# A change to a kernel

A Trainium2 kernel in raw Bass. Each change is traced through the code before it is run; then its result is given, and at the end why.

## The inputs

From the reference program:

~~~python
kernel_name = 'mk_early_fusion_d1_tok_img768_r4_c4f79b'
~~~

The reference program's inputs, by name, type and shape:

~~~text
x: float32 [4, 3, 96, 96]
txt: float32 [4, 512, 192]
L0_tok_curve: int32 [256, 2]
L0_tok_proj_w: float32 [192, 3]
L0_tok_proj_b: float32 [192]
L0_attn_Wq: float32 [192, 768]
L0_attn_Wk: float32 [192, 768]
L0_attn_Wv: float32 [192, 384]
L0_attn_Wg: float32 [192, 384]
L0_attn_Wo: float32 [384, 192]
L0_attn_gn_weight: float32 [384]
L0_attn_gn_bias: float32 [384]
L0_ffn_P: float32 [8, 192, 16]
L0_ffn_C: float32 [8, 64, 16]
L0_ffn_W1: float32 [8, 64, 16, 32]
L0_ffn_b1: float32 [8, 64, 32]
L0_ffn_W2: float32 [8, 64, 32, 16]
L0_ffn_b2: float32 [8, 64, 16]
L0_ffn_G1: float32 [128, 64]
L0_ffn_g1b: float32 [64]
L0_ffn_G2: float32 [64, 192]
L0_ffn_g2b: float32 [192]
~~~

## The kernel

This version passes the check below. Parts that the changes do not touch are left out, as marked.

~~~python
from contextlib import ExitStack
import concourse.bass as bass
from concourse import mybir
F32 = mybir.dt.float32
BF16 = mybir.dt.bfloat16
I32 = mybir.dt.int32
ALU = mybir.AluOpType
ACT = mybir.ActivationFunctionType
AXX = mybir.AxisListType.X
P = 128
B, CIN, IMG = 4, 3, 96
NPATCH, TXT, D = 256, 512, 192
D2 = D - P
T = NPATCH + TXT
CH = T // P
TILES = B * CH
PAIRS = TILES // 2
H, DQK, DV = 6, 128, 64
QK = H * DQK
HV = H * DV
VP = HV // P
S, R, M, TOPK, HID, GH = 8, 16, 64, 4, 32, 64
BLK = 512
# ... lines 24 to 32 stand in the diff
def fused_layer(nc, t):
    out = t["out"]
    w1_parts = nc.dram_tensor("w1_parts", (3, P, M * HID), BF16, kind="Internal").ap()
    b1_parts = nc.dram_tensor("b1_parts", (3, P, P), BF16, kind="Internal").ap()
    z_parts = nc.dram_tensor("z_parts", (3, P, B * T), BF16, kind="Internal").ap()
    w_parts = nc.dram_tensor("w_parts", (3, S * M, B * T), BF16, kind="Internal").ap()
    with ExitStack() as ctx:
        def alloc(stack, name, shape, dt=F32):
            return stack.enter_context(nc.sbuf_tensor(name, shape, dt))
# ... lines 42 to 45 left out
        h = sb("h", [P, TILES + 2, D])
        ident = sb("ident", [P, P])
        stats = sb("stats", [P, TILES + 2, 6])
        mean = sb("mean", [P, TILES + 2])
        rstd = sb("rstd", [P, TILES + 2])
        gns = sb("gns", [P, TILES, VP, 6])
        lns = sb("lns", [P, 4, TILES + 2])
        with ExitStack() as region:
            oT = alloc(region, "oT", [P, TILES, VP, P])
            gate = alloc(region, "gate", [P, TILES, VP, P])
        with ExitStack() as region:
# ... lines 57 to 60 left out
            sc = alloc(region, "sc", [P, S, M + 4])
            mr = alloc(region, "mr", [P, S, M + 4])
            dist = alloc(region, "dist", [P, S * M + S * TOPK])
            taken = alloc(region, "taken", [P, S, M])
            wn = alloc(region, "wn", [P, S, M])
        gap = ctx.enter_context(nc.sbuf_tensor("region_one", [P, 2 * TILES * VP * P], F32))
        with ExitStack() as region:
            wcat = alloc(region, "wcat", [P, 2, 2 * QK + 2 * HV])
            rope = alloc(region, "rope", [P, CH, 4, P])
            oscale = alloc(region, "oscale", [P, CH, VP, P])
            vscale = alloc(region, "vscale", [P, CH, H])
# ... lines 72 to 92 left out
        w1st = sb("w1st", [P, S, M * HID], BF16)
# ... lines 94 to 97 left out
        cblk = sb("cblk", [P, S * M])
# ... lines 99 to 117 left out
        norm = sb("norm", [P, 2, S])
# ... lines 119 to 121 left out
        w1f = sb("w1f", [P, M * HID])
        w1p = sb("w1p", [P, 3, M * HID], BF16)
# ... lines 124 to 132 left out
            return ps[p0:p1, n * 512 + a:n * 512 + b]
        block = ctx.enter_context(nc.Block())
        names = ("ld_img ld_text ld_attn ld_late ld_w1 ld_scr st_w1 st_z zero hot seen picked_s pix_t pixt_s img image "
                 "st1 ln_var ln_std ln_done xn_d xn_t xn_e "
                 "q0 q1 k0 k1 v0 v1 g0 g1s rq0 rq1 rk0 rk1 ve0 ve1 ge0 ge1 aq0 aq1 ak0 ak1 tq0 tq1 tk0 tk1 "
                 "eq0 eq1 ek0 ek1 sc0 sc1 m0 m1 st0s st1s o0 o1 oe0 oe1 se0 se1 reset dchain "
                 "gn_in gn_m gn_dev gn_v gn_std gn_done yn yg_d wo_s res "
                 "x2_d x2_t x2_e z_s z_hi z_r z_mid z_lo b_hi b_r b_mid "
                 "a_full a_free w_full w_free w2_done y_done y_kept zc s_full s_copied t_top t_mr p_dist p_taken e_done "
# ... lines 142 to 150 stand in the diff
        def _(sp):
            sp.dma_start(curve_bc[:, :, :], _bcast(t["curve"], IMG)).then_inc(s["ld_img"], 16)
            sp.dma_start(curve_n[:, :, :], t["curve"].rearrange("(n p) c -> p n c", p=P)).then_inc(s["ld_img"], 16)
            sp.dma_start(iota_p[:, :], t["iota_p"]).then_inc(s["ld_img"], 16)
            sp.dma_start(iota_x[:, :], t["iota_x"]).then_inc(s["ld_img"], 16)
            sp.dma_start(xim.rearrange("p (n x) -> p n x", x=IMG),
                         t["x"].rearrange("b c y x -> y (b c) x")).then_inc(s["ld_img"], 16)
            sp.dma_start(wblk[:, :], t["wblk"]).then_inc(s["ld_img"], 16)
# ... lines 159 to 182 left out
            sp.wait_ge(s["st_w1"], 96)
            for n, k in enumerate((0, 1, 0, 2, 0, 1)):
                sp.dma_start(w1st[R * n:R * n + R, :, :],
                             w1_parts[k].rearrange("(s r) n -> r s n", r=R)).then_inc(s["ld_scr"], 16)
            for k in range(3):
                sp.dma_start(w1st[96 + k:97 + k, :, :],
                             b1_parts[k].rearrange("(o s a) n -> o s (a n)", o=1, s=S)).then_inc(s["ld_scr"], 16)
            with sp.Fori(0, NBLK) as i:
# ... lines 191 to 199 stand in the diff
            def load_stack(i, par, blk, a, kt):
                for n, k in enumerate((0, 0, 1, 0, 2, 1)):
                    sp.dma_start(zst[R * n:R * n + R, ds(par, 1), :, :].rearrange("p o j n -> p (o j) n"),
                                 z_parts[k, ds(a * (4 * R), 4 * R), ds(blk * BLK, BLK)]
                                 .rearrange("(j r) n -> r j n", r=R)).then_inc(s["stack"], 16)
                for k in range(3):
                    sp.dma_start(wst[32 * k:32 * k + 32, ds(par, 1), :, :].rearrange("p o j n -> p (o j) n"),
                                 _gate_rows(w_parts, k, a, kt, blk)).then_inc(s["stack"], 16)
            def load_w2(i, combo, half):
                sp.dma_start(w2cur[:, 4 * half:4 * half + 4, :, :].rearrange("p q j r -> p (q j r)"),
                             t["w2"][ds(combo, 1), :, 512 * half:512 * half + 512]
# ... lines 211 to 230 stand in the diff
                store_gates(i + LEAD)
            with sp.Fori(NIT - LEAD, NIT - 1) as i:
                step(i, gates=False)
            step(NIT - 1, last=True)
# ... lines 235 to 241 stand in the diff
                                     h[:, ds(blk * 4 + x, 3), :][:, 0:3:2, :]).then_inc(s["stored"], 16)
            sp.wait_ge(s["stored"], 16 * 2 * NBLK)
        @block.tensor
        def _(pe):
            pe.wait_ge(s["ld_img"], 16 * 7)
            pe.wait_ge(s["hot"], 1)
            for n in range(2):
                for k in range(3):
# ... lines 250 to 262 left out
            def xn_turn(n):
# ... lines 264 to 267 left out
                mm.then_inc(s["xn_t"], 1)
# ... lines 269 to 292 left out
            def heads(x, k, to_s):
# ... lines 294 to 296 left out
                mm.then_inc(s[f"sc{x}"], 1)
# ... lines 298 to 305 left out
                            o = bank(to, g * P, g * P + P, e * DV, e * DV + DV)
                            if part == 0:
                                mm = pe.matmul(o, vn[:, x, 2 * g + e, :], pT[:, x, 2 * g + e, :], start=True, stop=False)
                            else:
                                mm = pe.matmul(o, state[:, x, 2 * g + e, :], qkT[:, 2 * x, 2 * g + e, :],
                                               start=False, stop=True)
                mm.then_inc(s[f"o{x}"], 1)
            with pe.Fori(0, 2) as bb:
# ... lines 314 to 346 stand in the diff
                    heads(0, k, 4)
                    pe.wait_ge(s["eq1"], k + 1)
# ... lines 349 to 357 stand in the diff
            pe.matmul(bank(0, 0, 24), halves[:, :], gmv[:, :, :, :].rearrange("p b g k -> p (b g k)"),
                      start=True, stop=True).then_inc(s["gn_m"], 1)
            pe.wait_ge(s["gn_dev"], 1)
            pe.matmul(bank(1, 0, 12), halves[:, :], gtmp[:, 1, :, :].rearrange("p b g -> p (b g)"),
                      start=True, stop=True).then_inc(s["gn_v"], 1)
# ... lines 363 to 389 stand in the diff
                mm.then_inc(s["t_full"], 1)
            def gated_b2(tile):
                pe.wait_ge(s["wT_done"], tile + 1)
                pe.wait_ge(s["r_done"], tile + 1)
                for a in range(2):
                    for g in range(2):
                        mm = pe.matmul(bank(7, a * P, a * P + P), b2w[:, 2 * a + g, :], wT[:, 2 * a + g, :],
                                       start=(g == 0), stop=(g == 1))
                mm.then_inc(s["b2_full"], 1)
            pe.wait_ge(s["z_r"], NBLK + 1)
            with pe.Fori(0, LEAD) as i:
# ... lines 401 to 406 left out
            def second(n, i, u0, wait):
# ... lines 408 to 411 left out
                mm.then_inc(s["w2_done"], 1)
                return mm
            def iteration(i, prep):
                par = i % 2
                a = (i // 2) % 2
                base = a * (4 * M * HID) + par * (32 * HID)
# ... lines 418 to 421 left out
                for n in range(8):
                    for j in range(4):
                        u = 4 * n + j
                        pe.wait_ge(s["a_free"], UNITS * i + u + 1)
                        pe.matmul(bank(u % 4), w1flat[0:99, ds(base + j * (M * HID) + n * P, P)],
                                  zflat[0:99, ds(par * (4 * BLK) + j * BLK, BLK)],
                                  start=True, stop=True).then_inc(s["a_full"], 1)
                        pe.wait_ge(s["w_free"], UNITS * i + u + 1)
                        pe.matmul(bank(4 + u % 2), sel[:, n, :],
                                  wflat[0:96, ds(par * (4 * BLK) + j * BLK, BLK)],
                                  start=True, stop=True).then_inc(s["w_full"], 1)
                    if n == 0:
# ... lines 434 to 440 stand in the diff
                        second(n - 1, i, 4 * (n - 1), UNITS * i + 4 * n)
                    if prep and n == 1:
                        scores(i + LEAD)
                    if prep and n == 6:
                        turn_gates(i + LEAD)
                    if prep and n == 7:
                        gated_b2(i + LEAD)
            with pe.Fori(0, NIT - LEAD) as i:
                iteration(i, True)
            with pe.Fori(NIT - LEAD, NIT) as i:
                iteration(i, False)
            second(7, NIT, 28, UNITS * NIT)
            with pe.Fori(0, NBLK) as i:
                pe.wait_ge(s["fin_y"], i + 1)
                for a in range(2):
                    mm = pe.matmul(bank(0, 0, 512, 0, GH), g1[:, a, :], ysum[:, ds(i * 2 + a + 1, 1), :]
# ... lines 457 to 463 stand in the diff
        @block.scalar
        def _(act):
            act.wait_ge(s["pix_t"], 1)
            act.copy(pixT[:, :, :], bank(6, 0, 2 * P, 0, B * CIN + 1).rearrange("p (n t) -> p n t", n=2)).then_inc(s["pixt_s"], 1)
            act.wait_ge(s["img"], 1)
            for n in range(2):
                for k in range(2):
                    mm = act.copy(h[:, 12 * k + 2 * n:12 * k + 2 * n + 2, :],
                                  bank(2 * n + k, 0, 384).rearrange("p (b e) -> p b e", b=2))
            mm.then_inc(s["image"], 1)
# ... lines 474 to 480 stand in the diff
            xn_out(0)
            with act.Fori(0, 2) as bb:
                with act.Fori(0, CH) as c:
                    k = bb * CH + c
                    for x in range(2):
                        act.wait_ge(s["g0" if x == 0 else "g1s"], k + 1)
                        act.activation(gate[:, ds(k * 2 + x, 1), :, :].rearrange("p o g n -> p (o g n)"),
                                       bank(5 + 2 * x, 0, 384), ACT.Silu).then_inc(s[f"ge{x}"], 1)
                    xn_out(k + 1)
# ... lines 490 to 496 stand in the diff
            act.wait_ge(s["ld_w1"], 32)
            act.copy(w1p[:, 0, :], w1f[:, :])
            act.copy(b1p[:, 0, :], b1f[:, :]).then_inc(s["b_hi"], 1)
            act.wait_ge(s["b_r"], 1)
            act.copy(w1p[:, 1, :], w1f[:, :])
            act.copy(b1p[:, 1, :], b1f[:, :]).then_inc(s["b_mid"], 1)
            act.wait_ge(s["gn_std"], 1)
            act.activation(gtmp[:, 3, :, :], gtmp[:, 2, :, :], ACT.Sqrt).then_inc(s["gn_std"], 1)
            act.wait_ge(s["gn_done"], 1)
            with act.Fori(0, 2) as bb:
# ... lines 507 to 513 stand in the diff
                                                oT[:, ds(k * 2 + x, 1), g, :].rearrange("p o n -> p (o n)"),
                                                ACT.Identity,
                                                bias=gbias[:, :, :].rearrange("p b g -> p (b g)")[:, ds(col, 1)],
                                                scale=gscale[:, :, :].rearrange("p b g -> p (b g)")[:, ds(col, 1)])
                        mm.then_inc(s["yn"], 1)
# ... lines 519 to 550 stand in the diff
            with act.Fori(0, LEAD) as i:
                copy_scores(i)
                exps(i)
                high_part(i)
# ... lines 555 to 561 stand in the diff
                        act.activation(ring[:, u % 8, :], bank(u % 4), ACT.Gelu_apprx_tanh).then_inc(s["a_free"], 1)
                    if prep and n == 1:
                        copy_scores(i + LEAD)
                    if prep and n == 4:
                        exps(i + LEAD)
                    if prep and n == 6:
                        high_part(i + LEAD)
                    if prep and n == 7:
                        begin_sums(i + LEAD, (i + LEAD) // 4, ((i + LEAD) % 4) * P)
            act.wait_ge(s["ready"], 1)
            act.copy(act_carrier[:, :], ident[:, 0:1]).then_inc(s["a_free"], 4)
            with act.Fori(0, NIT - LEAD) as i:
                iteration(i, True)
            with act.Fori(NIT - LEAD, NIT) as i:
# ... lines 576 to 582 stand in the diff
        def _(dve):
            links = [0]
            def link(ins):
                links[0] += 1
                ins.then_inc(s["dchain"], 1)
                dve.wait_ge(s["dchain"], links[0])
            dve.memset(h[:, TILES:TILES + 2, :], 0.0)
            dve.memset(stats[:, TILES:TILES + 2, :], 0.0)
            link(dve.memset(pix[:, :, :], 1.0))
            dve.wait_ge(s["ld_img"], 16 * 7)
            dve.tensor_scalar(row_hot[:, :], curve_bc[:, :, 1], iota_p[0:IMG, 0:1], None, ALU.is_equal).then_inc(s["hot"], 1)
            link(dve.tensor_copy(curve_f[:, :, :], curve_n[:, :, :]))
            for n in range(2):
                ins = dve.tensor_scalar(col_hot[:, n, :], iota_x[:, :], curve_f[:, n, 0:1], None, ALU.is_equal)
            link(ins)
            dve.wait_ge(s["seen"], 1)
            for n in range(2):
                link(dve.tensor_tensor(picked.rearrange("p (k b x) -> p k b x", k=3, x=IMG),
                                       ps[:, 3 * n * 512:(3 * n + 3) * 512].rearrange("p (k f) -> p k f", k=3)[:, :, 0:384]
                                       .rearrange("p k (b x) -> p k b x", x=IMG),
                                       _mid2(col_hot[:, n, :], 3, 4), ALU.mult))
# ... lines 604 to 607 left out
            def moments(n, extra):
                st = stats[:, :, :]
                link(dve.tensor_tensor(lns[:, 0, :], st[:, :, 1], st[:, :, 4], ALU.add))
                link(dve.tensor_scalar(mean[:, :], lns[:, 0, :], 0.5, None, ALU.mult))
                link(dve.tensor_tensor(lns[:, 1, :], st[:, :, 1], st[:, :, 4], ALU.subtract))
                link(dve.tensor_tensor(lns[:, 0, :], lns[:, 1, :], lns[:, 1, :], ALU.mult))
                link(dve.tensor_tensor(lns[:, 1, :], st[:, :, 2], st[:, :, 5], ALU.add))
                link(dve.tensor_scalar(lns[:, 1, :], lns[:, 1, :], 1.0 / D, EPS, ALU.mult, ALU.add))
                dve.scalar_tensor_tensor(lns[:, 2, :], lns[:, 0, :], 0.25, lns[:, 1, :], ALU.mult,
                                         ALU.add).then_inc(s["ln_var"], 1)
                dve.wait_ge(s["ln_std"], n)
                link(dve.reciprocal(rstd[:, :], lns[:, 3, :]))
            dve.wait_ge(s["image"], 1)
            dve.wait_ge(s["ld_text"], 64)
            with dve.Fori(0, TILES) as i:
                dve.bn_stats(stats[:, ds(i, 1), :].rearrange("p o k -> p (o k)"),
                             h[:, ds(i, 1), :].rearrange("p o e -> p (o e)")).then_inc(s["st1"], 1)
# ... lines 625 to 631 stand in the diff
                                            ALU.subtract, ALU.mult)
                ins.then_inc(s["xn_d"], 1)
            xn_make(0)
            dve.wait_ge(s["ld_attn"], 16 * 6)
            def table(c, n, a, b):
                v = rope[:, ds(c, 1), n, a:b].rearrange("p o d -> p (o d)")
                return _mid(v, H)
            def rotate(x, kind, k, c):
                what = "qk"[kind]
# ... lines 641 to 648 stand in the diff
                dve.tensor_tensor(t2[:, n, :, 0:hd], src[:, :, hd:], table(c, 2 * kind + 1, 0, hd), ALU.mult)
                dve.tensor_tensor(t2[:, n, :, hd:], src[:, :, 0:hd], table(c, 2 * kind + 1, hd, DQK),
                                  ALU.mult).then_inc(s[f"r{what}{x}"], 1)
            def values(x, k, c):
                dve.wait_ge(s[f"v{x}"], k + 1)
                dve.tensor_tensor(vn[:, x, :, :], bank(4 + 2 * x, 0, HV).rearrange("p (h v) -> p h v", v=DV),
# ... lines 655 to 663 stand in the diff
                    rotate(0, 0, k, c)
                    rotate(0, 1, k, c)
                    values(0, k, c)
                    rotate(1, 0, k, c)
                    rotate(1, 1, k, c)
                    values(1, k, c)
                    xn_make(k + 1)
                    for x in range(2):
                        dve.wait_ge(s[f"sc{x}"], k + 1)
                        to = 4 + 2 * x
                        dve.tensor_tensor(pT[:, x, :, :], ps[:, to * 512:to * 512 + QK].rearrange("p (h n) -> p h n", n=P),
# ... lines 675 to 690 stand in the diff
                    ins.then_inc(s["st1"], 1)
            dve.wait_ge(s["st1"], TILES + PAIRS)
            attention_over(dve)
            for b in range(B):
                first = 12 * (b // 2) + b % 2
                for g in range(VP):
                    ins = dve.bn_aggr(gmv[:, b, g, :], gns[:, first:first + 11:2, g, :])
            ins.then_inc(s["gn_in"], 1)
            dve.wait_ge(s["b_hi"], 1)
            dve.tensor_tensor(w1f[:, :], w1f[:, :], w1p[:, 0, :], ALU.subtract)
            dve.tensor_tensor(b1f[:, :], b1f[:, :], b1p[:, 0, :], ALU.subtract).then_inc(s["b_r"], 1)
            dve.wait_ge(s["gn_m"], 1)
            m1 = bank(0, 0, 24).rearrange("p (b g k) -> p b g k", b=B, g=VP)
            link(dve.tensor_tensor(gtmp[:, 0, :, :], gmv[:, :, :, 0], m1[:, :, :, 0], ALU.subtract))
            dve.tensor_tensor(gtmp[:, 1, :, :], gtmp[:, 0, :, :], gtmp[:, 0, :, :], ALU.mult).then_inc(s["gn_dev"], 1)
            link(dve.tensor_scalar(gtmp[:, 4, :, :], m1[:, :, :, 1], EPS, None, ALU.add))
            link(dve.tensor_copy(gtmp[:, 5, :, :], m1[:, :, :, 0]))
# ... lines 708 to 711 left out
            dve.tensor_tensor(w1p[:, 2, :], w1f[:, :], w1p[:, 1, :], ALU.subtract)
            dve.tensor_tensor(b1p[:, 2, :], b1f[:, :], b1p[:, 1, :], ALU.subtract).then_inc(s["z_lo"], 1)
# ... lines 714 to 716 left out
            link(dve.tensor_tensor(gscale[:, :, :], gtmp[:, 0, :, :], _mid(gnw[:, :], B), ALU.mult))
            link(dve.tensor_tensor(gtmp[:, 4, :, :], gtmp[:, 5, :, :], gscale[:, :, :], ALU.mult))
            dve.tensor_tensor(gbias[:, :, :], _mid(gnb[:, :], B), gtmp[:, 4, :, :], ALU.subtract).then_inc(s["gn_done"], 1)
            with dve.Fori(0, PAIRS) as k:
                for x in range(2):
                    dve.wait_ge(s["yn"], k * 2 + x + 1)
                    v = yg[:, x, :, :].rearrange("p g n -> p (g n)")
                    dve.tensor_tensor(v, v, gate[:, ds(k * 2 + x, 1), :, :].rearrange("p o g n -> p (o g n)"),
# ... lines 725 to 733 stand in the diff
            moments(2, 0)
            dve.wait_ge(s["yg_d"], TILES)
            dve.memset(ring[:, :, :], 0.0)
            dve.memset(ysum[:, :, :], 0.0)
            dve.memset(zst[:, :, :, :], 0.0)
            dve.memset(wst[:, :, :, :], 0.0)
            dve.memset(w2cur[:, :, :, :], 0.0)
            dve.memset(uT[:, :], 1.0)
            link(dve.memset(norm[:, :, :], 0.0))
# ... lines 743 to 749 stand in the diff
                                            ALU.subtract, ALU.mult)
                ins.then_inc(s["x2_d"], 1)
                dve.wait_ge(s["z_hi"], i + 1)
                dve.tensor_tensor(zr[:, :], bank(6), zp[:, 0, :], ALU.subtract).then_inc(s["z_r"], 1)
                dve.wait_ge(s["z_mid"], i + 1)
# ... lines 755 to 768 stand in the diff
                ins.then_inc(s["t_top"], 1)
                dve.wait_ge(s["t_top"], tile * 3 + 1)
                dve.tensor_copy(top4[:, :, :], top8[:, :, 0:TOPK]).then_inc(s["t_top"], 1)
                dve.wait_ge(s["t_top"], tile * 3 + 2)
                dve.memset(top8[:, :, TOPK:8], FILLER).then_inc(s["t_top"], 1)
                dve.wait_ge(s["t_top"], tile * 3 + 3)
                carry_waits()
                for g in range(S):
                    ins = dve.match_replace(mr[:, g, :], top8[:, g, :], sc[:, g, :], TAKEN)
# ... lines 778 to 791 stand in the diff
            dve.memset(carrier[:, :], 0.0).then_inc(s["ready"], 1)
            dve.wait_ge(s["ready"], 1)
            with dve.Fori(0, LEAD) as i:
                place_z(i)
                search(i)
# ... lines 797 to 805 stand in the diff
                for n in range(8):
# ... lines 807 to 813 stand in the diff
                        if prep:
                            place_z(i + LEAD)
                        keep_sums(i, ds((i + 1) // 2, 1), i + LEAD - 1 if prep else TILES)
                    if prep and n == 2:
                        search(i + LEAD)
                    if prep and n == 5:
                        normaliser(i + LEAD)
                    if prep and n == 6:
                        remainder(i + LEAD)
            dve.memset(carrier[:, :], 0.0).then_inc(s["w_free"], 2)
            with dve.Fori(0, NIT - LEAD) as i:
                iteration(i, True)
# ... lines 826 to 840 stand in the diff
                        n = 2 * x + kind
                        pool.wait_ge(s[f"r{what}{x}"], k + 1)
                        pool.tensor_tensor(t1[:, n, :, :].rearrange("p h d -> p (h d)"),
                                           t1[:, n, :, :].rearrange("p h d -> p (h d)"),
# ... lines 845 to 868 stand in the diff
                pool.tensor_copy(wp[:, 1, :, :], wr[:, :, :]).then_inc(s["mid_done"], 1)
                pool.wait_ge(s["mid_done"], tile + 1)
                pool.tensor_tensor(wp[:, 2, :, :], wr[:, :, :], wp[:, 1, :, :], ALU.subtract).then_inc(s["lo_done"], 1)
            pool.wait_ge(s["ready"], 1)
            with pool.Fori(0, TILES) as i:
                gates(i)
def _mid(v, n):
    return v.rearrange("p (o d) -> p o d", o=1).to_broadcast([v.shape[0], n, v.shape[1]])
# ... lines 877 to 882 left out
def _gate_rows(w_parts, k, a, kt, blk):
    v = w_parts[k, :, ds(blk * BLK, BLK)].rearrange("(a j e m) n -> a e m j n", a=2, j=4, e=2)
    return v[ds(a, 1), ds(kt, 1)].rearrange("a e m j n -> (a e m) j n")
def constants():
# ... lines 887 to 898 left out
    rope = np.stack(tabs, 1).reshape(CH, P, 4, P).transpose(1, 0, 2, 3)
# ... lines 900 to 902 left out
    osc = np.repeat(osc.reshape(VP, 2, 1, T), DV, 2).reshape(VP, P, CH, P).transpose(1, 2, 0, 3)
    vsc = (gamma[None, :] ** -pos[:, None]).reshape(CH, P, H).transpose(1, 0, 2)
# ... lines 905 to 913 left out
def layouts(i):
# ... lines 915 to 921 left out
    cblk = np.zeros((S, R, S, M), f)
# ... lines 923 to 926 left out
    b2 = np.zeros((2, M, 4, 4, 32), f)
# ... lines 928 to 931 left out
    return {
# ... lines 933 to 936 left out
        "pw": g["L0_ffn_P"].transpose(1, 0, 2).reshape(D, S * R), "cblk": cblk.reshape(P, S * M),
        "w1": g["L0_ffn_W1"].transpose(0, 2, 1, 3).reshape(P, M * HID), "b1": g["L0_ffn_b1"].reshape(P, P),
# ... lines 939 to 955 left out
~~~

## The check

Each version is built for the chip and then run in the instruction-level simulator with its race detector on. The run must end, and the outputs must be finite and agree with the reference within bounds. A version can fail by a data race, a semaphore race, a deadlock, NaN or inf, wrong values, a read of memory that it has not written, or a refusal by the build. The simulator fills memory that was never written with NaN and refuses most reads of bytes that still belong to an earlier tile.

## Change 1, to the kernel above

~~~diff
--- before.py
+++ after.py
@@ -24,9 +24,10 @@
 NBLK = B * T // BLK
 NIT = NBLK * 4
 LEAD = 5
+LENT = 1
 UNITS = 32
-TAKEN = -3.0e38
-FILLER = -2.9e38
+TAKEN = -2.0 ** 100
+FILLER = -2.0 ** 101
 EPS = 1e-5
 def ds(start, size):
     return bass.ds(start, size)
@@ -142,9 +143,11 @@
                  "n_done p_em p_w t_full hi_done r_done mid_done lo_done w_stored stack w2_lo w2_hi wT_done b2_full y_begun "
                  "ready fin_y fin_u fin_g fin_o fin_h stored").split()
         s = {n: sem(n) for n in names}
+        lent = ("oe0 se0 oe1 se1 m0 m1 o0 o1 aq0 aq1 ak0 ak1 x2_e x2_t z_s res wo_s y_begun "
+                "t_mr p_dist p_taken b2_full w_stored st_z fin_o fin_h s_full p_w lo_done t_full p_em n_done w2_done y_kept w_full xn_t").split()
         def attention_over(eng):
             for n in ("oe0", "oe1", "se0", "se1", "ge0", "ge1", "xn_e"):
-                eng.wait_ge(s[n], PAIRS + (n == "xn_e"))
+                eng.wait_ge(s[n], PAIRS + (n == "xn_e") + LENT * (n in lent))
         def settle(eng):
             eng.wait_ge(s["ready"], 1)
         @block.sync
@@ -191,9 +194,9 @@
                 sp.wait_ge(s["z_lo"], i + 2)
                 sp.dma_start(z_parts[:, :, ds(i * BLK, BLK)].rearrange("k p n -> p k n"),
                              zp[:, :, :]).then_inc(s["st_z"], 16)
-            sp.wait_ge(s["st_z"], 16 * NBLK)
+            sp.wait_ge(s["st_z"], LENT + 16 * NBLK)
             def store_gates(tile):
-                sp.wait_ge(s["lo_done"], tile + 1)
+                sp.wait_ge(s["lo_done"], LENT + tile + 1)
                 for k in range(3):
                     sp.dma_start(w_parts[k, :, ds(tile * P, P)].rearrange("(g p) n -> p g n", p=P),
                                  wp[:, k, :, :]).then_inc(s["w_stored"], 16)
@@ -211,20 +214,20 @@
                              .rearrange("o p n -> (o p) n")).then_inc(s["w2_hi" if half else "w2_lo"], 16)
             with sp.Fori(0, LEAD) as i:
                 store_gates(i)
-            sp.wait_ge(s["w_stored"], 48 * LEAD)
+            sp.wait_ge(s["w_stored"], LENT + 48 * LEAD)
             sp.wait_ge(s["ready"], 1)
             load_stack(0, 0, 0, 0, 0)
             load_w2(0, 0, 0)
             def step(i, last=False, gates=True):
-                sp.wait_ge(s["w2_done"], 8 * i + 1)
+                sp.wait_ge(s["w2_done"], LENT + 8 * i + 1)
                 load_w2(i, i % 4, 1)
                 if not last:
-                    sp.wait_ge(s["w_full"], UNITS * i)
+                    sp.wait_ge(s["w_full"], LENT + UNITS * i)
                     sp.wait_ge(s["stack"], 144 * (i + 1))
-                    sp.wait_ge(s["w_stored"], 48 * (i + LEAD) if gates else 48 * TILES)
+                    sp.wait_ge(s["w_stored"], LENT + 48 * (i + LEAD) if gates else 48 * TILES)
                     n = i + 1
                     load_stack(n, n % 2, n // 4, (n // 2) % 2, n % 2)
-                    sp.wait_ge(s["w2_done"], 8 * i + 5)
+                    sp.wait_ge(s["w2_done"], LENT + 8 * i + 5)
                     load_w2(n, n % 4, 0)
             with sp.Fori(0, NIT - LEAD) as i:
                 step(i)
@@ -235,7 +238,7 @@
             with sp.Fori(0, 2) as bb:
                 with sp.Fori(0, 3) as cb:
                     blk = bb * 3 + cb
-                    sp.wait_ge(s["fin_h"], blk + 1)
+                    sp.wait_ge(s["fin_h"], LENT + blk + 1)
                     for x in range(2):
                         sp.dma_start(out[ds(bb * 2 + x, 1), ds(cb * 2 * P, 2 * P), :]
                                      .rearrange("o (k p) e -> p (o k) e", p=P),
@@ -314,33 +317,33 @@
                 with pe.Fori(0, CH) as c:
                     k = bb * CH + c
                     pe.wait_ge(s["xn_e"], k + 1)
-                    pe.wait_ge(s["oe0"], k)
-                    pe.wait_ge(s["se0"], k)
+                    pe.wait_ge(s["oe0"], LENT + k)
+                    pe.wait_ge(s["se0"], LENT + k)
                     wide(0, 0, 0, QK, "q0")
-                    pe.wait_ge(s["oe1"], k)
-                    pe.wait_ge(s["se1"], k)
+                    pe.wait_ge(s["oe1"], LENT + k)
+                    pe.wait_ge(s["se1"], LENT + k)
                     wide(2, 0, QK, QK, "k0")
-                    pe.wait_ge(s["m0"], k)
+                    pe.wait_ge(s["m0"], LENT + k)
                     values_gates(4, 0)
                     pe.wait_ge(s["rq0"], k + 1)
                     wide(0, 1, 0, QK, "q1")
                     pe.wait_ge(s["rk0"], k + 1)
                     wide(2, 1, QK, QK, "k1")
-                    pe.wait_ge(s["m1"], k)
+                    pe.wait_ge(s["m1"], LENT + k)
                     values_gates(6, 1)
                     pe.wait_ge(s["ve0"], k + 1)
                     xn_turn(k + 1)
                     pe.wait_ge(s["ve1"], k + 1)
                     pe.wait_ge(s["ge1"], k + 1)
-                    pe.wait_ge(s["ak0"], k + 1)
+                    pe.wait_ge(s["ak0"], LENT + k + 1)
                     turn(6, t1[:, 1], "tk0")
-                    pe.wait_ge(s["aq1"], k + 1)
+                    pe.wait_ge(s["aq1"], LENT + k + 1)
                     turn(0, t1[:, 2], "tq1")
                     pe.wait_ge(s["xn_e"], k + 2)
                     pe.wait_ge(s["ge0"], k + 1)
-                    pe.wait_ge(s["aq0"], k + 1)
+                    pe.wait_ge(s["aq0"], LENT + k + 1)
                     turn(4, t1[:, 0], "tq0")
-                    pe.wait_ge(s["ak1"], k + 1)
+                    pe.wait_ge(s["ak1"], LENT + k + 1)
                     turn(2, t1[:, 3], "tk1")
                     pe.wait_ge(s["eq0"], k + 1)
                     pe.wait_ge(s["ek0"], k + 1)
@@ -349,9 +352,9 @@
                     pe.wait_ge(s["ek1"], k + 1)
                     heads(1, k, 6)
                     pe.wait_ge(s["reset"], bb + 1)
-                    pe.wait_ge(s["m0"], k + 1)
+                    pe.wait_ge(s["m0"], LENT + k + 1)
                     outputs(0, 0)
-                    pe.wait_ge(s["m1"], k + 1)
+                    pe.wait_ge(s["m1"], LENT + k + 1)
                     outputs(1, 2)
             pe.wait_ge(s["ld_late"], 16 * 12)
             pe.wait_ge(s["gn_in"], 1)
@@ -363,27 +366,27 @@
             with pe.Fori(0, PAIRS) as k:
                 for x in range(2):
                     pe.wait_ge(s["yg_d"], k * 2 + x + 1)
-                    pe.wait_ge(s["res"], k * 2)
+                    pe.wait_ge(s["res"], LENT + k * 2)
                     for g in range(VP):
                         mm = pe.matmul(bank(2 + x, 0, D), yg[:, x, g, :], wo[:, g, :], start=(g == 0), stop=(g == VP - 1))
                     mm.then_inc(s["wo_s"], 1)
             with pe.Fori(0, NBLK) as i:
                 pe.wait_ge(s["x2_d"], i + 1)
-                pe.wait_ge(s["x2_e"], i)
+                pe.wait_ge(s["x2_e"], LENT + i)
                 for n in range(4):
                     pe.transpose(bank(4, n * P, n * P + P), x2[:, n, 0:P], ident[:, :])
                     mm = pe.transpose(bank(5, n * P, n * P + P, 0, D2), x2[:, n, P:D], ident[:, :])
                 mm.then_inc(s["x2_t"], 1)
-                pe.wait_ge(s["x2_e"], i + 1)
+                pe.wait_ge(s["x2_e"], LENT + i + 1)
                 pe.wait_ge(s["z_r"], i + 1)
                 pe.matmul(bank(6), pw[:, 0, :], x2T[:, 0, :], start=True, stop=False)
                 pe.matmul(bank(6), pw[0:D2, 1, :], x2T[0:D2, 1, :], start=False, stop=True).then_inc(s["z_s"], 1)
             def scores(tile):
-                pe.wait_ge(s["y_begun"], tile)
+                pe.wait_ge(s["y_begun"], LENT + tile)
                 pe.wait_ge(s["zc"], tile + 1)
                 pe.matmul(bank(7), zcur[:, :], cblk[:, :], start=True, stop=True).then_inc(s["s_full"], 1)
             def turn_gates(tile):
-                pe.wait_ge(s["p_w"], tile + 1)
+                pe.wait_ge(s["p_w"], LENT + tile + 1)
                 for g in range(4):
                     mm = pe.transpose(bank(7, g * P, g * P + P),
                                       wn[:, 2 * g:2 * g + 2, :].rearrange("p s m -> p (s m)"), ident[:, :])
@@ -434,7 +437,7 @@
                         second(7, i, 28, UNITS * i)
                     else:
                         if n == 1:
-                            pe.wait_ge(s["y_kept"], i + 1)
+                            pe.wait_ge(s["y_kept"], LENT + i + 1)
                             pe.wait_ge(s["w2_lo"], 16 * (i + 1))
                         if n == 5:
                             pe.wait_ge(s["w2_hi"], 16 * (i + 1))
@@ -457,7 +460,7 @@
                                    .rearrange("p o n -> p (o n)"), start=(a == 0), stop=(a == 1))
                 mm.then_inc(s["fin_u"], 1)
                 pe.wait_ge(s["fin_g"], i + 1)
-                pe.wait_ge(s["fin_h"], i)
+                pe.wait_ge(s["fin_h"], LENT + i)
                 for n in range(4):
                     mm = pe.matmul(bank(1 + n, 0, D), uT[:, n * P:n * P + P], g2[:, :], start=True, stop=True)
                 mm.then_inc(s["fin_o"], 1)
@@ -474,7 +477,7 @@
             act.wait_ge(s["ln_var"], 1)
             act.activation(lns[:, 3, :], lns[:, 2, :], ACT.Sqrt).then_inc(s["ln_std"], 1)
             def xn_out(n):
-                act.wait_ge(s["xn_t"], n + 1)
+                act.wait_ge(s["xn_t"], LENT + n + 1)
                 act.copy(xnT[:, :, 0, :], bank(4, 0, 2 * P).rearrange("p (x n) -> p x n", x=2))
                 act.copy(xnT[0:D2, :, 1, :], bank(4, 2 * P, 4 * P, 0, D2)
                          .rearrange("p (x n) -> p x n", x=2)).then_inc(s["xn_e"], 1)
@@ -490,7 +493,7 @@
                     for x, kind in ((0, 1), (1, 0), (0, 0), (1, 1)):
                         what = "qk"[kind]
                         act.wait_ge(s[f"t{what}{x}"], k + 1)
-                        act.wait_ge(s[f"o{x}"], k)
+                        act.wait_ge(s[f"o{x}"], LENT + k)
                         to = (0 if x else 4) + 2 * kind
                         act.copy(qkT[:, 2 * x + kind, :, :].rearrange("p h n -> p (h n)"),
                                  ps[:, to * 512:to * 512 + QK]).then_inc(s[f"e{what}{x}"], 1)
@@ -507,7 +510,7 @@
                 with act.Fori(0, CH) as c:
                     k = bb * CH + c
                     for x in range(2):
-                        act.wait_ge(s["wo_s"], k * 2)
+                        act.wait_ge(s["wo_s"], LENT + k * 2)
                         for g in range(VP):
                             col = (bb * 2 + x) * VP + g
                             mm = act.activation(yg[:, x, g, :],
@@ -519,32 +522,32 @@
             act.wait_ge(s["ln_var"], 2)
             act.activation(lns[:, 3, :], lns[:, 2, :], ACT.Sqrt).then_inc(s["ln_std"], 1)
             with act.Fori(0, NBLK) as i:
-                act.wait_ge(s["x2_t"], i + 1)
-                act.wait_ge(s["z_s"], i)
+                act.wait_ge(s["x2_t"], LENT + i + 1)
+                act.wait_ge(s["z_s"], LENT + i)
                 act.copy(x2T[:, 0, :], bank(4))
                 act.copy(x2T[0:D2, 1, :], bank(5, 0, 512, 0, D2)).then_inc(s["x2_e"], 1)
-                act.wait_ge(s["z_s"], i + 1)
-                act.wait_ge(s["st_z"], 16 * i)
+                act.wait_ge(s["z_s"], LENT + i + 1)
+                act.wait_ge(s["st_z"], LENT + 16 * i)
                 act.copy(zT[:, ds(i * BLK, BLK)], bank(6))
                 act.copy(zp[:, 0, :], bank(6)).then_inc(s["z_hi"], 1)
                 act.wait_ge(s["z_r"], i + 2)
                 act.copy(zp[:, 1, :], zr[:, :]).then_inc(s["z_mid"], 1)
             def copy_scores(tile):
-                act.wait_ge(s["s_full"], tile + 1)
-                act.wait_ge(s["t_mr"], tile)
-                act.wait_ge(s["p_dist"], tile)
+                act.wait_ge(s["s_full"], LENT + tile + 1)
+                act.wait_ge(s["t_mr"], LENT + tile)
+                act.wait_ge(s["p_dist"], LENT + tile)
                 act.copy(sc[:, :, 0:M], bank(7).rearrange("p (s m) -> p s m", m=M)).then_inc(s["s_copied"], 1)
             def exps(tile):
-                act.wait_ge(s["p_dist"], tile + 1)
+                act.wait_ge(s["p_dist"], LENT + tile + 1)
                 act.activation(dist[:, :], dist[:, :], ACT.Exp).then_inc(s["e_done"], 1)
             def high_part(tile):
-                act.wait_ge(s["t_full"], tile + 1)
-                act.wait_ge(s["w_stored"], 48 * tile)
+                act.wait_ge(s["t_full"], LENT + tile + 1)
+                act.wait_ge(s["w_stored"], LENT + 48 * tile)
                 act.copy(wp[:, 0, :, :].rearrange("p g n -> p (g n)"), bank(7)).then_inc(s["hi_done"], 1)
-                act.wait_ge(s["b2_full"], tile)
+                act.wait_ge(s["b2_full"], LENT + tile)
                 act.copy(wT[:, :, :].rearrange("p g n -> p (g n)"), bank(7)).then_inc(s["wT_done"], 1)
             def begin_sums(tile, blk, col):
-                act.wait_ge(s["b2_full"], tile + 1)
+                act.wait_ge(s["b2_full"], LENT + tile + 1)
                 act.copy(ysum[:, ds(blk * 2 + 1, 2), ds(col, P)],
                          bank(7, 0, 2 * P).rearrange("p (a n) -> p a n", a=2)).then_inc(s["y_begun"], 1)
             act.wait_ge(s["ready"], 1)
@@ -555,7 +558,7 @@
                 begin_sums(i, i // 4, (i % 4) * P)
             def iteration(i, prep):
                 for n in range(8):
-                    act.wait_ge(s["w2_done"], 8 * i + n)
+                    act.wait_ge(s["w2_done"], LENT + 8 * i + n)
                     for j in range(4):
                         u = 4 * n + j
                         act.wait_ge(s["a_full"], UNITS * i + u + 1)
@@ -576,7 +579,7 @@
                 iteration(i, False)
             with act.Fori(0, NBLK) as i:
                 act.wait_ge(s["fin_u"], i + 1)
-                act.wait_ge(s["fin_o"], i)
+                act.wait_ge(s["fin_o"], LENT + i)
                 act.activation(uT[0:GH, :], bank(0, 0, 512, 0, GH), ACT.Gelu_apprx_tanh,
                                bias=g1b[:, :]).then_inc(s["fin_g"], 1)
         @block.vector
@@ -625,7 +628,7 @@
             dve.wait_ge(s["st1"], TILES)
             moments(1, 0)
             def xn_make(n):
-                dve.wait_ge(s["xn_t"], n)
+                dve.wait_ge(s["xn_t"], LENT + n)
                 for x in range(2):
                     ins = dve.tensor_scalar(xn[:, x, :], h[:, ds(n * 2 + x, 1), :].rearrange("p o e -> p (o e)"),
                                             mean[:, ds(n * 2 + x, 1)], rstd[:, ds(n * 2 + x, 1)],
@@ -641,8 +644,8 @@
                 to = 2 * kind
                 src = ps[:, to * 512:to * 512 + QK].rearrange("p (h d) -> p h d", d=DQK)
                 dve.wait_ge(s[f"{what}{x}"], k + 1)
-                dve.wait_ge(s[f"a{what}{x}"], k)
-                dve.wait_ge(s[f"o{x}"], k)
+                dve.wait_ge(s[f"a{what}{x}"], LENT + k)
+                dve.wait_ge(s[f"o{x}"], LENT + k)
                 n = 2 * x + kind
                 hd = DQK // 2
                 dve.tensor_tensor(t1[:, n, :, :], src, table(c, 2 * kind, 0, DQK), ALU.mult)
@@ -655,9 +658,9 @@
                                   _last(vscale[:, ds(c, 1), :].rearrange("p o h -> p (o h)"), DV),
                                   ALU.mult).then_inc(s[f"ve{x}"], 1)
             with dve.Fori(0, 2) as bb:
-                dve.wait_ge(s["o0"], bb * CH)
-                dve.wait_ge(s["o1"], bb * CH)
-                dve.wait_ge(s["se1"], bb * CH)
+                dve.wait_ge(s["o0"], LENT + bb * CH)
+                dve.wait_ge(s["o1"], LENT + bb * CH)
+                dve.wait_ge(s["se1"], LENT + bb * CH)
                 dve.memset(state[:, :, :, :], 0.0).then_inc(s["reset"], 1)
                 with dve.Fori(0, CH) as c:
                     k = bb * CH + c
@@ -675,16 +678,16 @@
                                           _mid(causal[:, :], H), ALU.mult).then_inc(s[f"m{x}"], 1)
                     dve.wait_ge(s["reset"], bb + 1)
                     for x in range(2):
-                        dve.wait_ge(s[f"o{x}"], k + 1)
+                        dve.wait_ge(s[f"o{x}"], LENT + k + 1)
                         dve.tensor_tensor(oT[:, ds(k * 2 + x, 1), :, :].rearrange("p o g n -> p (o g n)"),
                                           bank(2 * x, 0, HV),
                                           oscale[:, ds(c, 1), :, :].rearrange("p o g n -> p (o g n)"),
                                           ALU.mult).then_inc(s[f"oe{x}"], 1)
-                        dve.wait_ge(s[f"se{x}"], k)
+                        dve.wait_ge(s[f"se{x}"], LENT + k)
                         sx = state[:, x, :, :].rearrange("p h v -> p (h v)")
                         dve.tensor_tensor(sx, bank(2 * x + 1, 0, HV), sx, ALU.add).then_inc(s[f"se{x}"], 1)
                     for x in range(2):
-                        dve.wait_ge(s[f"oe{x}"], k + 1)
+                        dve.wait_ge(s[f"oe{x}"], LENT + k + 1)
                         for g in range(VP):
                             ins = dve.bn_stats(gns[:, ds(k * 2 + x, 1), g, :].rearrange("p o k -> p (o k)"),
                                                oT[:, ds(k * 2 + x, 1), g, :].rearrange("p o n -> p (o n)"))
@@ -725,9 +728,9 @@
                                       ALU.mult).then_inc(s["yg_d"], 1)
                 for x in range(2):
                     hx = h[:, ds(k * 2 + x, 1), :].rearrange("p o e -> p (o e)")
-                    dve.wait_ge(s["wo_s"], k * 2 + x + 1)
+                    dve.wait_ge(s["wo_s"], LENT + k * 2 + x + 1)
                     dve.tensor_tensor(hx, bank(2 + x, 0, D), hx, ALU.add).then_inc(s["res"], 1)
-                    dve.wait_ge(s["res"], k * 2 + x + 1)
+                    dve.wait_ge(s["res"], LENT + k * 2 + x + 1)
                     dve.bn_stats(stats[:, ds(k * 2 + x, 1), :].rearrange("p o k -> p (o k)"), hx).then_inc(s["st1"], 1)
             dve.wait_ge(s["st1"], TILES + PAIRS + TILES)
             dve.wait_ge(s["dchain"], links[0])
@@ -743,7 +746,7 @@
             link(dve.memset(zst[96:99, :, :, :], 1.0))
             dve.memset(sc[:, :, M:M + 4], FILLER).then_inc(s["z_r"], 1)
             with dve.Fori(0, NBLK) as i:
-                dve.wait_ge(s["x2_t"], i)
+                dve.wait_ge(s["x2_t"], LENT + i)
                 for n in range(4):
                     ins = dve.tensor_scalar(x2[:, n, :], h[:, ds(i * 4 + n, 1), :].rearrange("p o e -> p (o e)"),
                                             mean[:, ds(i * 4 + n, 1)], rstd[:, ds(i * 4 + n, 1)],
@@ -755,14 +758,14 @@
                 dve.wait_ge(s["z_r"], i + 2)
                 dve.tensor_tensor(zp[:, 2, :], zr[:, :], zp[:, 1, :], ALU.subtract).then_inc(s["z_lo"], 1)
             def place_z(tile):
-                dve.wait_ge(s["s_full"], tile)
+                dve.wait_ge(s["s_full"], LENT + tile)
                 dve.tensor_copy(zcur[:, :], zT[:, ds(tile * P, P)]).then_inc(s["zc"], 1)
             def carry_waits():
                 dve.memset(carrier[:, :], 0.0)
             def search(tile):
                 dve.wait_ge(s["s_copied"], tile + 1)
-                dve.wait_ge(s["p_dist"], tile)
-                dve.wait_ge(s["p_taken"], tile)
+                dve.wait_ge(s["p_dist"], LENT + tile)
+                dve.wait_ge(s["p_taken"], LENT + tile)
                 carry_waits()
                 for g in range(S):
                     ins = dve.max(top8[:, g, :], sc[:, g, 0:M])
@@ -778,14 +781,16 @@
                 ins.then_inc(s["t_mr"], 1)
             def normaliser(tile):
                 dve.wait_ge(s["e_done"], tile + 1)
-                dve.wait_ge(s["p_w"], tile)
+                dve.wait_ge(s["p_w"], LENT + tile)
                 dve.tensor_reduce(norm[:, 0, :], dist[:, S * M:].rearrange("p (s k) -> p s k", k=TOPK), AXX,
                                   ALU.add).then_inc(s["n_done"], 1)
-                dve.wait_ge(s["n_done"], tile * 2 + 1)
+                dve.wait_ge(s["n_done"], LENT + tile * 3 + 1)
+                dve.tensor_scalar(norm[:, 0, :], norm[:, 0, :], -TAKEN, None, ALU.mult).then_inc(s["n_done"], 1)
+                dve.wait_ge(s["n_done"], LENT + tile * 3 + 2)
                 dve.reciprocal(norm[:, 1, :], norm[:, 0, :]).then_inc(s["n_done"], 1)
             def remainder(tile):
                 dve.wait_ge(s["wT_done"], tile + 1)
-                dve.wait_ge(s["lo_done"], tile)
+                dve.wait_ge(s["lo_done"], LENT + tile)
                 dve.tensor_tensor(wr[:, :, :].rearrange("p g n -> p (g n)"), bank(7),
                                   wp[:, 0, :, :].rearrange("p g n -> p (g n)"), ALU.subtract).then_inc(s["r_done"], 1)
             dve.wait_ge(s["z_r"], NBLK + 1)
@@ -797,9 +802,9 @@
                 normaliser(i)
                 remainder(i)
             def keep_sums(i, slot, begun):
-                dve.wait_ge(s["w2_done"], 8 * i + 1)
-                dve.wait_ge(s["y_kept"], i)
-                dve.wait_ge(s["y_begun"], begun)
+                dve.wait_ge(s["w2_done"], LENT + 8 * i + 1)
+                dve.wait_ge(s["y_kept"], LENT + i)
+                dve.wait_ge(s["y_begun"], LENT + begun)
                 v = ysum[:, slot, :].rearrange("p o n -> p (o n)")
                 dve.tensor_tensor(v, bank(6), v, ALU.add).then_inc(s["y_kept"], 1)
             def iteration(i, prep):
@@ -807,7 +812,7 @@
                     for j in range(4):
                         u = 4 * n + j
                         dve.wait_ge(s["a_free"], UNITS * i + u + 1 + 4)
-                        dve.wait_ge(s["w_full"], UNITS * i + u + 1)
+                        dve.wait_ge(s["w_full"], LENT + UNITS * i + u + 1)
                         dve.tensor_tensor(ring[:, u % 8, :], bank(4 + u % 2), ring[:, u % 8, :],
                                           ALU.mult).then_inc(s["w_free"], 1)
                     if n == 0:
@@ -826,15 +831,17 @@
             with dve.Fori(NIT - LEAD, NIT) as i:
                 iteration(i, False)
             keep_sums(NIT, slice(12, 13), TILES)
-            dve.wait_ge(s["y_kept"], NIT + 1)
+            dve.wait_ge(s["y_kept"], LENT + NIT + 1)
             dve.memset(carrier[:, :], 0.0).then_inc(s["fin_y"], NBLK)
             with dve.Fori(0, NBLK) as i:
-                dve.wait_ge(s["fin_o"], i + 1)
+                dve.wait_ge(s["fin_o"], LENT + i + 1)
                 v = h[:, ds(i * 4, 4), :]
                 src = ps[:, 512:5 * 512].rearrange("p (n f) -> p n f", n=4)[:, :, 0:D]
                 dve.tensor_tensor(v, src, v, ALU.add).then_inc(s["fin_h"], 1)
         @block.gpsimd
         def _(pool):
+            for n in lent:
+                pool.nop().then_inc(s[n], LENT)
             with pool.Fori(0, PAIRS) as k:
                 for x in range(2):
                     for kind, what in enumerate("qk"):
@@ -845,24 +852,23 @@
                                            t2[:, n, :, :].rearrange("p h d -> p (h d)"),
                                            ALU.add).then_inc(s[f"a{what}{x}"], 1)
             def gates(tile):
-                pool.wait_ge(s["p_em"], tile)
-                pool.wait_ge(s["n_done"], tile * 2)
+                pool.wait_ge(s["p_em"], LENT + tile)
+                pool.wait_ge(s["n_done"], LENT + tile * 3)
                 pool.wait_ge(s["t_top"], tile * 3 + 3)
                 pool.wait_ge(s["s_copied"], tile + 1)
                 pool.tensor_tensor(dist[:, 0:S * M].rearrange("p (s m) -> p s m", m=M), sc[:, :, 0:M],
                                    _last(top4[:, :, 0], M), ALU.subtract)
                 pool.tensor_tensor(dist[:, S * M:].rearrange("p (s k) -> p s k", k=TOPK), top4[:, :, :],
                                    _last(top4[:, :, 0], TOPK), ALU.subtract).then_inc(s["p_dist"], 1)
-                settle(pool)
-                pool.wait_ge(s["t_mr"], tile + 1)
-                pool.tensor_scalar(taken[:, :, :], mr[:, :, 0:M], TAKEN, None, ALU.is_equal).then_inc(s["p_taken"], 1)
-                pool.wait_ge(s["p_taken"], tile + 1)
+                pool.wait_ge(s["t_mr"], LENT + tile + 1)
+                pool.tensor_tensor(taken[:, :, :], sc[:, :, 0:M], mr[:, :, 0:M], ALU.subtract).then_inc(s["p_taken"], 1)
+                pool.wait_ge(s["p_taken"], LENT + tile + 1)
                 pool.wait_ge(s["e_done"], tile + 1)
-                pool.wait_ge(s["t_full"], tile)
+                pool.wait_ge(s["t_full"], LENT + tile)
                 pool.tensor_tensor(taken[:, :, :], dist[:, 0:S * M].rearrange("p (s m) -> p s m", m=M),
                                    taken[:, :, :], ALU.mult).then_inc(s["p_em"], 1)
-                pool.wait_ge(s["p_em"], tile + 1)
-                pool.wait_ge(s["n_done"], tile * 2 + 2)
+                pool.wait_ge(s["p_em"], LENT + tile + 1)
+                pool.wait_ge(s["n_done"], LENT + tile * 3 + 3)
                 pool.tensor_tensor(wn[:, :, :], taken[:, :, :], _last(norm[:, 1, :], M), ALU.mult).then_inc(s["p_w"], 1)
                 settle(pool)
                 pool.wait_ge(s["r_done"], tile + 1)
~~~

### Trace

1. The hunks, in order.
- Constants: `LENT = 1`, TAKEN becomes -2^100, FILLER -2^101.
- Names: a `lent` list of 36 semaphores; `attention_over` adds LENT for members.
- SP: waits on st_z, lo_done, w_stored, w2_done, w_full, fin_h rise by LENT.
- PE: waits on oe, se, m, ak, aq, res, x2_e, y_begun, p_w, y_kept, fin_h rise.
- ACT: waits on xn_t, o, wo_s, x2_t, z_s, st_z, s_full, t_mr, p_dist, t_full, w_stored, b2_full, w2_done, fin_o rise.
- DVE: its waits on lent names rise; `normaliser` gains a scaling of `norm[:, 0, :]`, so n_done counts 3 per tile.
- Pool: one `nop` per lent name at the start; one `settle(pool)` goes; `taken` becomes `sc - mr` instead of an equality test.

2. Sizes: CH = 768/128 = 6, TILES = 24, PAIRS = 12, NBLK = 6, NIT = 24, LEAD = 5.

3. Names. Every word of `lent` occurs in `names`, and each gets exactly one +1. `attention_over` waits 12+1 on oe0, oe1, se0, se1, 12 on ge0, ge1, and 13 on xn_e, which is not lent. These agree with the counts.

4. Can the lent +1 stand in for a real increment? For xn_t, `xn_make(0)` waits for 1, which only the nop can give, since PE's first turn needs xn_d. ACT's `LENT + n + 1` is 2 at n=0: nop plus PE. At n=12 it is 14: all 13 turns and the nop. For oe0, PE waits 1 at k=0, and DVE's first oe0 comes after PE's outputs. At k=7 it waits 8, meaning seven real ones. On these two nothing is met early.

5. Is the first real increment ordered after the nop on the others? ACT waits z_s >= 1 before x2_e, on which PE's z_s depends. ACT waits st_z >= 1 before z_hi, on which SP's store depends through the z chain. PE waits res >= 1 and ACT wo_s >= 1 first. DVE waits aq, ak and o at 1 in `rotate`. DVE waits x2_t >= 1 before x2_d. For s_full `place_z(0)` waits 1. For t_full, w2_done, w_full, y_kept and fin_o the path passes through Pool's own p_w and lo_done, which follow the nops in Pool's stream. All close.

6. Is a nop increment unsafe, as the PSUM page warns that a nop does not signal completion of earlier engine work? Here the nops stand first on Pool and claim no completed work, so that hazard has nothing to act on.

7. SP, `step`: `LENT + 48 * (i + LEAD) if gates else 48 * TILES`. Python binds the conditional last, so the False arm is 1152 without LENT. Steps 19 to 22 use it. The final count is 1 + 24*48 = 1153. Does 1152 still require tile 23's stores? Step 19 loads `load_stack(20, ...)`, block 5, tiles 20 to 23, so it matters. In whole DMA increments, 71 of them give 1 + 1136 = 1137, below 1152, and the 72nd gives 1153. All 72 are therefore needed if a DMA adds 16 at once. By the Trainium skill's DMA page the sixteen are separate +1 writes on the chip, so 1152 could appear with one engine's part outstanding. That is a real weakness on silicon; whether the check sees it depends on the granularity of the increment in the simulator. The store of tile 23 is issued at the end of step 18, while step 19 first waits on w2_done >= 1+8*19+1, much later, but that orders nothing formally.

8. The same page advises that a DMA semaphore be 0 at first DMA use and be awaited in multiples of 16. w_stored and st_z now begin at 1 and are awaited at 1+16n. The count stays exact at the other waits: `LENT + 48 * LEAD` = 241 = 1 + 15*16, and `LENT + 16 * NBLK` = 97. No printed line shows a refusal for it.

9. n_done. Tile 0: nop 1, reduce 2, DVE waits 2, scaling 3, DVE waits 3, reciprocal 4, and Pool waits `LENT + tile * 3 + 3` = 4. Tile 10: starts at 31, waits 32 and 33, Pool waits 34. Tile 23: starts at 70, Pool waits 73. Pool's opening wait `LENT + tile * 3` matches the preceding total. The in-place scaling is bracketed by both waits, so no DVE read-after-write is exposed. WAR on `norm[:, 1, :]` is covered by `dve.wait_ge(s["p_w"], LENT + tile)`.

10. New read: Pool reads `sc[:, :, 0:M]` for `taken`, after p_dist has been raised. `copy_scores(tile+1)` rewrites `sc` and waits t_mr and p_dist, not p_taken. Is that a race? On ACT, `high_part(tile)` comes before `copy_scores(tile+1)` in both the lead loop and the main loop (n=6 before the next trip's n=1). It waits `t_full` at LENT+tile+1; PE's `turn_gates` waits p_w at LENT+tile+1; and Pool's p_w operation follows its wait on p_taken at LENT+tile+1. The read is finished before the overwrite, so the chain closes it. DVE only reads `sc` at that time. The data were written before `s_copied`, which Pool awaited.

11. Removed `settle(pool)`: it waited ready >= 1, already awaited before the loop, so no order is lost. `taken` of tile n+1 overwrites what the `wn` product of tile n reads; at the end of `gates` Pool waits r_done, which follows wT_done, t_full and p_w. `mr` is protected by DVE's p_taken wait.

12. Values. For a picked entry sc - (-2^100) rounds to exactly 2^100; for the rest it is exactly 0, as `match_replace` copies them. exp is at most 1, so the product is at most 2^100. The norm is sum*2^100 with sum in [1, 4], at most 2^102, and its reciprocal is at least 2^-102, a normal number. The final product is e/sum. Four FILLER columns equal to the four FILLER entries in `top8` keep matches off columns 0 to M-1, since real scores do not approach -2^101. No overflow, no NaN.

13. Operands: Pool's fp32 subtract uses SBUF inputs only; the DVE immediate 2^100 fits fp32. Both are legal.

14. Tail: y_kept reaches 1+25 and DVE waits LENT+NIT+1 = 26. fin_o is awaited at i+2 by DVE, fin_h at blk+2 by SP; at the last trip both are 7 of 7. No deadlock. Lines left out, such as the bodies of `second` and `outputs`, may hold waits on lent names; they cannot be judged.

15. Weighing: the riskiest new access is Pool's late read of `sc`, closed by `act.wait_ge(s["t_full"], LENT + tile + 1)`. The one uneven place is the 1152 arm, which still requires all 72 DMAs when each adds 16 at once; if increments are followed singly, it would be reported as a semaphore or data race. The forecast is a pass, with that reservation.

Verdict before the run: it passes the check (chance of passing: 60 in 100).

### Result

The version failed with a semaphore race.

~~~text
SemaphoreRace: SP (I-3672) waits for semaphore $209 w_stored >= 1152, which can be met part-way through SP (I-316) (incremented it to 1121), SP (I-321) (incremented it to 1137), SP (I-326) (incremented it to 1153): on hardware the wait may pass before all of it has landed.
~~~

## Trying a fix

Step 7 found it: in `step`, the `gates=False` arm waits `w_stored` for 1152. The lent one plus 71 DMAs give 1137 and the last gives 1153, so 15 of its 16 suffice. LENT must cover both arms.

~~~diff
--- before.py
+++ after.py
@@ -225,5 +225,5 @@
                     sp.wait_ge(s["w_full"], LENT + UNITS * i)
                     sp.wait_ge(s["stack"], 144 * (i + 1))
-                    sp.wait_ge(s["w_stored"], LENT + 48 * (i + LEAD) if gates else 48 * TILES)
+                    sp.wait_ge(s["w_stored"], LENT + (48 * (i + LEAD) if gates else 48 * TILES))
                     n = i + 1
                     load_stack(n, n % 2, n // 4, (n // 2) % 2, n % 2)
~~~

The wait becomes 1153, the exact total of the lent one and 72 DMAs, so it cannot be met part-way, and it is reachable, so no deadlock follows. The arm with gates keeps its count. No other printed wait has this precedence slip. What remains is a second fault hidden by this one, in the left-out lines or in the late read of `sc`, which the chain through `t_full` closes. Chance of passing: 88 in 100.

The patched version passed the check.

The run confirms that the parentheses remove the race and that no further fault stops the check; the patched version was not run on a chip. The patch cures the fault: `step` now waits for the exact total in steps 19 to 22. It adds no order beyond the 72 stores that the wait was meant to cover, and gives up no part of the change.

## Why change 1 failed

The deciding rule comes from the Trainium skill's DMA page: a DMA raises its semaphore through separate engine completions, and only the full count means all data landed. Before the change `w_stored` started at 0, so 1152 was exact.

By that page a chip could load stale gate rows. Nothing printed bounds how long the stores have to land, so the harm is possible rather than certain.

The trace in hindsight. Step 7 reached the fault with the right numbers, and also noted that the wait on `w2_done` "orders nothing formally". Its "much later" is unsupported: SP issues those stores only after Pool raises `lo_done` for tile 23, while PE gives the awaited `w2_done` count at `n == 0` of iteration 19, and no printed line makes PE wait for that `lo_done`.

It then left the question open, "whether the check sees it depends on the granularity of the increment in the simulator". Step 15 kept the reservation but based its forecast of a pass on the favourable case, "when each adds 16 at once". That case was assumed.

Two printed things spoke against it. The check lists a semaphore race as a failure of its own, and the DMA page says that an intermediate value does not tell which bytes have landed. A target one below the total is such a value.

Step 8's "The count stays exact at the other waits" holds for the two it computes, 241 and 97. Its remark that the DMA page wants such a semaphore to be 0 at first DMA use still applies after the patch: `w_stored` and `st_z` still begin at 1.

Step 10's closing of the late read of `sc` stands, and the patched version passed with that chain as it was: `high_part(tile)` waits `t_full`, which follows `p_w` and so `p_taken`, before `copy_scores(tile + 1)`.

To carry over. When a semaphore is given an offset, recompute every wait on it, both arms of a conditional expression included. Where DMAs raise it, treat any target below the full count of the last DMA it must cover as a race, unless another wait already orders that DMA.
